# A change to a kernel

A Trainium2 kernel in Tile for eight cores. Each change is traced through the code before it is run; then its result is given, and at the end why.

## The reference

~~~python
import numpy as np
import jax
import jax.numpy as jnp
def _softmax(x, axis=-1):
    return jax.nn.softmax(x, axis=axis)
def _gelu(x):
    return jax.nn.gelu(x, approximate=True)
def _silu(x):
    return jax.nn.silu(x)
def _sigmoid(x):
    return jax.nn.sigmoid(x)
def _layernorm(x, axis=-1, eps=1e-05):
    m = jnp.mean(x, axis=axis, keepdims=True)
    v = jnp.var(x, axis=axis, keepdims=True)
    return (x - m) / jnp.sqrt(v + eps)
def _scatter_add(tgt, idx, src, axis=0):
    return tgt.at[idx].add(src)
def _segment_sum(src, seg, n):
    return jax.ops.segment_sum(src, seg, n)
kernel_name = 'mk_adj_preln_d1_adj_r2_e95156'
def setup_float32(seed: int=0):
    np.random.seed(seed)
    _w = jnp.asarray
    def _rec_inputs():
        import jax
        import jax.numpy as jnp
        _gk = jax.random.key(0)
        x = -0.0005207 + 1.001 * jax.random.normal(jax.random.fold_in(_gk, 1), (4096, 128), jnp.float32)
        _w = (1.0 + jnp.arange(4096, dtype=jnp.float32)) ** (-0.5)
        _w = _w / _w.mean()
        _pij = jnp.clip(0.000488281 * _w[:, None] * _w[None, :], 0.0, 1.0)
        _a = jax.random.uniform(jax.random.fold_in(_gk, 2), (4096, 4096)) < _pij
        _a = jnp.logical_or(_a, jnp.eye(4096, dtype=bool))
        _af = _a.astype(jnp.float32)
        _af = _af * jax.random.uniform(jax.random.fold_in(_gk, 3), (4096, 4096), jnp.float32, 0.05, 1)
        adj = _af
        return (x, adj)
    x, adj = _rec_inputs()
    def _L0_gnn_setup():
        import jax, jax.numpy as jnp
        import numpy as np
        N = 4096
        D = 128
        L = 3
        def _cxin_conv(x, a, eps, W, b):
            ax = a @ x
            h = ax + (1.0 + eps[0]) * ax
            for i in range(L):
                h = jax.nn.relu(h @ W[i].T + b[i])
            return h
        key = jax.random.key(0)
        ks = jax.random.split(key, 8)
        s = 1.0 / np.sqrt(D)
        return {'x1': jax.random.normal(ks[0], (N, D), jnp.float32), 'x2': jax.random.normal(ks[1], (N, D), jnp.float32), 'G1': jax.random.uniform(ks[2], (N, N), jnp.float32), 'G2': jax.random.uniform(ks[3], (N, N), jnp.float32), 'eps1': jnp.zeros((1,), jnp.float32), 'eps2': jnp.zeros((1,), jnp.float32), 'W1': jax.random.normal(ks[4], (L, D, D), jnp.float32) * s, 'b1': jnp.zeros((L, D), jnp.float32), 'W2': jax.random.normal(ks[5], (L, D, D), jnp.float32) * s, 'b2': jnp.zeros((L, D), jnp.float32), 'Wm': jax.random.normal(ks[6], (D, 2 * D), jnp.float32) * (1.0 / np.sqrt(2 * D)), 'bm': jnp.zeros((D,), jnp.float32)}
    _L0_gnn_all = _L0_gnn_setup()
    _L0_gnn_in = {k: v for k, v in _L0_gnn_all.items() if k in ('x2', 'eps1', 'eps2', 'W1', 'b1', 'W2', 'b2', 'Wm', 'bm')}
    del _L0_gnn_all
    return {'x': x, 'adj': adj, 'L0_gnn_x2': _L0_gnn_in['x2'], 'L0_gnn_eps1': _L0_gnn_in['eps1'], 'L0_gnn_eps2': _L0_gnn_in['eps2'], 'L0_gnn_W1': _L0_gnn_in['W1'], 'L0_gnn_b1': _L0_gnn_in['b1'], 'L0_gnn_W2': _L0_gnn_in['W2'], 'L0_gnn_b2': _L0_gnn_in['b2'], 'L0_gnn_Wm': _L0_gnn_in['Wm'], 'L0_gnn_bm': _L0_gnn_in['bm']}
def reference_float32(x, adj, L0_gnn_x2, L0_gnn_eps1, L0_gnn_eps2, L0_gnn_W1, L0_gnn_b1, L0_gnn_W2, L0_gnn_b2, L0_gnn_Wm, L0_gnn_bm):
    import jax
    import jax.numpy as jnp
    def _L0_gnn_ref(x1, x2, G1, G2, eps1, eps2, W1, b1, W2, b2, Wm, bm):
        import jax, jax.numpy as jnp
        import numpy as np
        N = 4096
        D = 128
        L = 3
        def _cxin_conv(x, a, eps, W, b):
            ax = a @ x
            h = ax + (1.0 + eps[0]) * ax
            for i in range(L):
                h = jax.nn.relu(h @ W[i].T + b[i])
            return h
        out1 = _cxin_conv(x1, G1, eps1, W1, b1)
        out2 = _cxin_conv(x2, G2, eps2, W2, b2)
        merged = jnp.concatenate((out1, out2), axis=1)
        return merged @ Wm.T + bm
    h = jnp.maximum(_layernorm(x, axis=-1), 0.0)
    x = x + _L0_gnn_ref(h, L0_gnn_x2, adj, adj, L0_gnn_eps1, L0_gnn_eps2, L0_gnn_W1, L0_gnn_b1, L0_gnn_W2, L0_gnn_b2, L0_gnn_Wm, L0_gnn_bm)
    return x
_drawn_inputs = setup_float32
def setup_float32(seed=0):
    import zlib
    import numpy as np
    out = dict(_drawn_inputs(seed))
    spreads = {'L0_gnn_b1': (0.0, 0.1), 'L0_gnn_b2': (0.0, 0.1), 'L0_gnn_bm': (0.0, 0.1)}
    factors = {}
    for name, (base, spread) in spreads.items():
        noise = np.random.default_rng([zlib.crc32(name.encode()), seed]).standard_normal(out[name].shape)
        drawn = base * np.exp(spread * noise) if base else spread * noise
        out[name] = jnp.asarray(drawn.astype(out[name].dtype))
    for name, factor in factors.items():
        out[name] = (out[name] * factor).astype(out[name].dtype)
    return out
def setup_inputs():
    return {k: jnp.asarray(v).astype(jnp.bfloat16) for k, v in setup_float32(0).items()}
def reference(**inputs):
    out = reference_float32(**{k: v.astype(jnp.float32) for k, v in inputs.items()})
    return jax.tree.map(lambda v: v.astype(jnp.bfloat16), out)
~~~

## The kernel

This version passes the check below.

~~~python
from contextlib import ExitStack
import concourse.bass as bass
from concourse import mybir
from concourse.libnrt import get_dma_mask_from_physical
from concourse.replica_groups import logical_to_physical_core_id
from concourse.masks import make_identity
BF = mybir.dt.bfloat16
F32 = mybir.dt.float32
ALU = mybir.AluOpType
ACTF = mybir.ActivationFunctionType
ENG = mybir.EngineType
KT = 16
R = 512
H = 2048
WARM = 6
CHUNKS = [(0, 2, 128), (256, 2, 128)]
def input_shard_spec():
    return {
        "adj": (None, "hbm"),
        "x": ("hbm", None),
        "L0_gnn_x2": ("hbm", None),
    }
def kernel(tc, ins, outs):
    nc = tc.nc
    x, adj, x2 = ins["x"], ins["adj"], ins["L0_gnn_x2"]
    W = [ins["L0_gnn_W1"], ins["L0_gnn_W2"]]
    B = [ins["L0_gnn_b1"], ins["L0_gnn_b2"]]
    EPS = [ins["L0_gnn_eps1"], ins["L0_gnn_eps2"]]
    Wm, bm = ins["L0_gnn_Wm"], ins["L0_gnn_bm"]
    out = outs[0]
    n_ = [t_ * p_ for _, t_, p_ in CHUNKS]
    with ExitStack() as es:
        sb = es.enter_context(tc.tile_pool(name="sb", bufs=1))
        ps = es.enter_context(tc.tile_pool(name="ps", bufs=1, space=bass.MemoryType.PSUM))
        es.enter_context(tc.manual_schedule())
        def st(shape, dt, name):
            return sb.tile(shape, dt, name=name, tag=name)
        def pt(shape, dt, name, tag, bufs):
            return ps.tile(shape, dt, name=name, tag=tag, bufs=bufs)
        xg = [st([128, 4, 128], BF, f"xg{g}") for g in range(4)]
        x2t = [st([128, 1, 1024], BF, f"x2t{h}") for h in range(2)]
        def rows(t, k0, n):
            return t[k0 * 128:(k0 + n) * 128, :].rearrange("(k p) d -> p k d", p=128)
        wr = [st([128, 3, 128], BF, f"wr{b}") for b in range(2)]
        wmr = st([128, 256], BF, "wmr")
        sm = st([6, 128], BF, "sm")
        bmr = st([1, 128], BF, "bmr")
        epsb = st([128, 2], BF, "epsb")
        xres = [st([p_, t_, 128], BF, f"xres{ch}") for ch, (_, t_, p_) in enumerate(CHUNKS)]
        nc.sync.dma_start(out=xg[0][:], in_=rows(x, 0, 4))
        w0r = st([128, 128], BF, "w0r")
        nc.scalar.dma_start(out=w0r[:], in_=W[1][0])
        nc.scalar.preload_act_table(ACTF.Sqrt)
        ident = st([128, 128], BF, "ident")
        make_identity(nc, ident[:])
        for b in (1, 0):
            nc.gpsimd.dma_start(out=epsb[:, b:b + 1], in_=EPS[b][:].partition_broadcast(128))
        def xload(g, i):
            nc.gpsimd.dma_start(out=xg[g][:, 2 * i:2 * i + 2], in_=rows(x, 4 * g + 2 * i, 2))
        xload(1, 0)
        gpid = nc.gpsimd.partition_id()
        for b in range(2):
            nc.gpsimd.dma_start(out=sm[3 * b:3 * b + 3, :], in_=B[b][:, :])
        nc.gpsimd.remote_dma_hostgen_rebase()
        order = [("t", 0), (0, 0, 2), (0, 2, 2), (1, 0, 4), (0, 4, 4), (1, 4, 4), ("t", 1), (0, 8, 4), (0, 12, 4),
                 (1, 8, 4), (1, 12, 4)]
        at = {pc_: st([128, pc_[2], R], BF, f"at{pc_[0]}_{pc_[1]}") for pc_ in order if len(pc_) == 3}
        for arm in tc.SwitchCoreId([ENG.SP], n=256):
            rank = arm.logical % 8
            g, p = rank // 2, rank % 2
            for pc_ in order:
                if pc_[0] == "t":
                    nc.sync.dma_start_transpose(out=x2t[pc_[1]][:], in_=x2[pc_[1] * 1024:(pc_[1] + 1) * 1024, :])
                else:
                    s, k0, nk = pc_
                    off = H * (p if s else 1 - p) + R * g
                    nc.sync.dma_start_transpose(out=at[pc_][:], in_=adj[off:off + R, k0 * 128:(k0 + nk) * 128])
        pace = st([1, 8], BF, "pace")
        def after(i, pc_):
            nc.gpsimd.tensor_copy(out=pace[0:1, i:i + 1], in_=at[pc_][0:1, 0, 0:1])
        def wload(b):
            nc.gpsimd.dma_start(out=wr[b][:], in_=W[b][:, :, :].rearrange("l o i -> (l o) i").rearrange(
                "(p r) i -> p r i", r=3))
        after(0, (0, 0, 2))
        xload(1, 1)
        after(1, (0, 2, 2))
        xload(2, 0)
        after(2, (1, 0, 4))
        xload(2, 1)
        after(3, (0, 4, 4))
        xload(3, 0)
        after(4, (1, 4, 4))
        xload(3, 1)
        nc.gpsimd.tensor_copy(out=pace[0:1, 5:6], in_=x2t[1][0:1, 0, 0:1])
        wload(0)
        after(6, (0, 8, 4))
        wload(1)
        after(7, (0, 12, 4))
        nc.gpsimd.dma_start(out=wmr[:], in_=Wm[:, :])
        nc.gpsimd.dma_start(out=bmr[:], in_=bm[:].rearrange("(o d) -> o d", o=1))
        for ch, (r0, t_, p_) in enumerate(CHUNKS):
            nc.gpsimd.dma_start(out=xres[ch][:], in_=x[bass.ds((gpid // 2) * R + r0, t_ * p_), :].rearrange(
                "(p t) d -> p t d", t=t_))
        def atk(s, k):
            for (s_, k0, nk), t in at.items():
                if s_ == s and k0 <= k < k0 + nk:
                    return t[:, k - k0, :]
        junk = st([128, 512], BF, "junk")
        nc.vector.memset(junk[:], 0.0)
        ones = st([1, 128], BF, "ones")
        nc.vector.memset(ones[:], 1.0)
        lneps = st([128, 1], F32, "lneps")
        nc.vector.memset(lneps[:], 1e-5)
        wp = pt([128, 512], F32, "warm", "mlp", 2)
        for _ in range(WARM):
            nc.tensor.matmul(wp[:], lhsT=junk[:, 0:128], rhs=junk[:], start=True, stop=True)
        hg = [st([128, 4, 128], BF, f"hg{g}") for g in range(4)]
        rs_, mv_ = {}, {}
        def stats(g):
            xv = xg[g]
            stt = st([128, 4, 6], F32, f"stt{g}")
            mv = st([128, 4, 2], F32, f"mv{g}")
            rs = st([128, 4], F32, f"rs{g}")
            for k in range(4):
                nc.vector.bn_stats(out=stt[:, k, :], in_=xv[:, k, :])
            for k in range(4):
                nc.vector.bn_aggr(out=mv[:, k, :], in_=stt[:, k, :])
            nc.scalar.activation(out=rs[:], in_=mv[:, :, 1], func=ACTF.Sqrt, bias=lneps[:])
            rs_[g], mv_[g] = rs, mv
        def norm(g):
            xv, rs, mv = xg[g], rs_[g], mv_[g]
            nc.vector.reciprocal(rs[:], rs[:])
            nb = st([128, 4], F32, f"nb{g}")
            nc.vector.scalar_tensor_tensor(out=nb[:], in0=mv[:, :, 0], scalar=-1.0, in1=rs[:], op0=ALU.mult, op1=ALU.mult)
            for k in range(2):
                nc.vector.tensor_scalar(hg[g][:, k, :], xv[:, k, :], rs[:, k:k + 1], nb[:, k:k + 1],
                                        op0=ALU.mult, op1=ALU.add)
            nc.vector.tensor_scalar(hg[g][:, 0:2, :], hg[g][:, 0:2, :], 0.0, None, op0=ALU.max)
            for k in range(2, 4):
                nc.scalar.activation(out=hg[g][:, k, :], in_=xv[:, k, :], func=ACTF.Relu,
                                     bias=nb[:, k:k + 1], scale=rs[:, k:k + 1])
        x2s = [st([128, 4, 128], BF, f"x2s{g}") for g in range(4)]
        esc = st([128, 2], F32, "esc")
        w0t = st([128, 128], BF, "w0t")
        def start():
            p = pt([128, 128], BF, "pw0", "mlp", 2)
            nc.tensor.transpose(p[:], w0r[:], ident[:])
            nc.scalar.activation(out=w0t[:], in_=p[:], func=ACTF.Copy)
            nc.scalar.activation(out=esc[:], in_=epsb[:], func=ACTF.Copy, bias=2.0)
        def flip(g):
            p = pt([128, 4, 128], F32, f"px{g}", "mlp", 2)
            for k in range(4):
                j = (4 * (g % 2) + k) * 128
                nc.tensor.matmul(p[:, k, :], lhsT=x2t[g // 2][:, 0, j:j + 128], rhs=w0t[:], start=True, stop=True)
            nc.scalar.activation(out=x2s[g][:], in_=p[:], func=ACTF.Copy, scale=esc[:, 1:2])
        stat = [[hg[k // 4][:, k % 4, :] for k in range(KT)], [x2s[k // 4][:, k % 4, :] for k in range(KT)]]
        acc = {}
        def main(s, b, ks, chunks=None):
            chunks = [(0, R)] if s == 0 else [(r0, n_[i]) for i, (r0, _, _) in enumerate(CHUNKS) if chunks in (None, i)]
            for r0, n in chunks:
                if (s, r0, b) not in acc:
                    acc[s, r0, b] = pt([128, n], F32, f"acc{s}{r0}{b}", f"acc{s}{r0}{b}", 1)
            for k in ks:
                for r0, n in chunks:
                    nc.tensor.matmul(acc[s, r0, b][:], lhsT=stat[b][k], rhs=atk(s, k)[:, r0:r0 + n],
                                     start=(k == 0), stop=(k == KT - 1))
        wt = st([128, 2, 3, 128], BF, "wt")
        wmt = st([128, 2, 128], BF, "wmt")
        bias = st([128, 6], F32, "bias")
        def weights(b):
            p = pt([128, 6, 128], BF, f"pw{b}", "mlp", 2)
            for r in range(3):
                nc.tensor.transpose(p[:, r, :], wr[b][:, r, :], ident[:])
            if b:
                for h in range(2):
                    nc.tensor.transpose(p[:, 3 + h, :], wmr[:, h * 128:(h + 1) * 128], ident[:])
                nc.tensor.transpose(p[:, 5, 0:6], sm[:, :], ident[0:6, 0:6])
            nc.vector.tensor_copy(out=wt[:, b].rearrange("q l o -> q (l o)").rearrange("q (p r) -> q r p", r=3), in_=p[:, 0:3, :])
            if b:
                nc.vector.tensor_copy(out=wmt[:], in_=p[:, 3:5, :])
                nc.vector.tensor_copy(out=bias[:], in_=p[:, 5, 0:6])
            else:
                nc.vector.tensor_scalar(wt[:, b, 0, :], wt[:, b, 0, :], esc[:, b:b + 1], None, op0=ALU.mult)
        part = [st([128, 2, 256], BF, f"part{h}") for h in range(2)]
        own = [st([128, n], BF, f"own{ch}") for ch, n in enumerate(n_)]
        def send_out(b):
            for h in range(2):
                dst, src = part[h][:, b, :], acc[0, 0, b][:, h * 256:(h + 1) * 256]
                if b == 0:
                    nc.scalar.activation(out=dst, in_=src, func=ACTF.Copy)
                else:
                    nc.vector.tensor_copy(out=dst, in_=src)
        start()
        stats(0)
        flip(0)
        norm(0)
        main(0, 1, range(0, 2))
        main(0, 0, range(0, 2))
        flip(1)
        main(0, 1, range(2, 4))
        main(0, 0, range(2, 4))
        main(1, 1, range(0, 4))
        main(1, 0, range(0, 4))
        stats(1)
        norm(1)
        main(0, 1, range(4, 8))
        main(0, 0, range(4, 8))
        stats(2)
        norm(2)
        main(1, 1, range(4, 8))
        main(1, 0, range(4, 8))
        flip(2)
        flip(3)
        main(0, 0, range(8, 12))
        main(0, 1, range(8, 12))
        stats(3)
        norm(3)
        for b in (1, 0):
            main(0, b, range(12, 16))
            send_out(b)
        weights(0)
        main(1, 1, range(8, 12))
        main(1, 0, range(8, 12))
        weights(1)
        recv = [st([128, 2, 256], BF, f"recv{h}") for h in range(2)]
        gat = [st([p_, 8, t_, 128], BF, f"gat{ch}") for ch, (_, t_, p_) in enumerate(CHUNKS)]
        osb = [st([p_, t_, 128], BF, f"osb{ch}") for ch, (_, t_, p_) in enumerate(CHUNKS)]
        with tc.collective(replica_groups=[list(range(8))],
                           shared_outs=[t[:] for t in (*recv, *gat)], sems=2 + len(CHUNKS)) as cc:
            for arm in tc.SwitchCoreId([ENG.Pool], n=256):
                base, rank, node = arm.logical - arm.logical % 8, arm.logical % 8, arm.node_id_4
                p0 = logical_to_physical_core_id(base + (rank ^ 1), node)
                for ch in range(2):
                    cc.remote_dma(recv[ch][:], part[ch][:], remote_sem=cc.sems[ch], pid=p0 % 8,
                                  routing_id=arm.pa.rid,
                                  dma_engine_mask=get_dma_mask_from_physical(int(arm) % 128, p0))
            for ch in range(2):
                cc.wait_inc(cc.sems[ch], 16, acquire=[recv[ch][:]])
            def evac(b, t, src, bi):
                if b == 0:
                    nc.scalar.activation(out=t, in_=src, func=ACTF.Relu, bias=bi)
                else:
                    nc.vector.tensor_scalar(t, src, bi, 0.0, op0=ALU.add, op1=ALU.max)
            cur = {}
            def own_out(ch):
                nc.scalar.activation(out=own[ch][:], in_=acc[1, CHUNKS[ch][0], 0][:], func=ACTF.Copy)
            def tile(ch, l, b):
                return pt([128, n_[ch]], F32, f"pm{ch}{l}{b}", f"acc00{b}" if ch else "mlp", 1 if ch else 2)
            def recv_in(ch):
                nc.tensor.matmul(acc[1, CHUNKS[ch][0], 1][:], lhsT=ident[:], rhs=recv[ch][:, 1, :], start=False, stop=False)
                pm = tile(ch, 0, 0)
                nc.tensor.matmul(pm[:], lhsT=wt[:, 0, 0, :], rhs=recv[ch][:, 0, :], start=True, stop=False)
                nc.tensor.matmul(pm[:], lhsT=wt[:, 0, 0, :], rhs=own[ch][:], start=False, stop=True)
                h_out(ch, 0, 0, pm)
            def h_out(ch, l, b, pm):
                t = st([128, n_[ch]], BF, f"h{ch}{l}{b}")
                evac(b, t[:], pm[:], bias[:, 3 * b + l:3 * b + l + 1])
                cur[ch, b] = t[:]
            def first(ch):
                h_out(ch, 0, 1, acc[1, CHUNKS[ch][0], 1])
            def layer(ch, l):
                for b in (1, 0):
                    pm = tile(ch, l, b)
                    nc.tensor.matmul(pm[:], lhsT=wt[:, b, l, :], rhs=cur[ch, b], start=True, stop=True)
                    h_out(ch, l, b, pm)
            pf = {}
            def residual(ch):
                for t in range(CHUNKS[ch][1]):
                    p = pt([128, 128], F32, f"pf{ch}{t}", f"acc1{CHUNKS[ch][0]}{t}", 1)
                    nc.tensor.matmul(p[:], lhsT=ident[:], rhs=xres[ch][:, t, :], start=True, stop=False)
                    nc.tensor.matmul(p[:], lhsT=ones[:], rhs=bmr[:], start=False, stop=False)
                    pf[ch, t] = p
            def final(ch):
                t_ = CHUNKS[ch][1]
                for t in range(t_):
                    for b in (1, 0):
                        lt = cur[ch, b].rearrange("q (p t) -> q t p", t=t_)[:, t, :]
                        nc.tensor.matmul(pf[ch, t][:], lhsT=lt, rhs=wmt[:, b, :], start=False, stop=(b == 0))
                for t in range(t_):
                    if ch == 0 or t:
                        nc.scalar.activation(out=osb[ch][:, t, :], in_=pf[ch, t][:], func=ACTF.Copy)
                    else:
                        nc.vector.tensor_copy(out=osb[ch][:, t, :], in_=pf[ch, t][:])
            main(1, 0, range(12, KT), 0)
            own_out(0)
            main(1, 1, range(12, 15), 0)
            main(1, 0, range(12, KT), 1)
            own_out(1)
            recv_in(0)
            main(1, 1, range(15, KT), 0)
            first(0)
            main(1, 1, range(12, 14), 1)
            layer(0, 1)
            recv_in(1)
            main(1, 1, range(14, KT), 1)
            first(1)
            residual(0)
            layer(0, 2)
            layer(1, 1)
            final(0)
            residual(1)
            layer(1, 2)
            final(1)
            for arm in tc.SwitchCoreId([ENG.Pool, ENG.SP], n=256):
                base, rank, node = arm.logical - arm.logical % 8, arm.logical % 8, arm.node_id_4
                p0 = logical_to_physical_core_id(base, node)
                if rank == 0:
                    me = int(arm) % 128
                    tot = sum(bin(get_dma_mask_from_physical(
                        logical_to_physical_core_id(base + k, node), me)).count("1") for k in range(1, 8))
                    def blocks(ch):
                        r0, t_, p_ = CHUNKS[ch]
                        return out[:, :].rearrange("(k r) d -> k r d", k=8)[:, r0:r0 + t_ * p_, :].rearrange(
                            "k (p t) d -> p k (t d)", t=t_)
                    for ch in range(2):
                        nc.sync.dma_start(out=blocks(ch)[:, 0], in_=osb[ch][:].rearrange("p t d -> p (t d)"))
                    for ch in range(2):
                        cc.wait_inc(cc.sems[2 + ch], tot, acquire=[gat[ch][:]])
                        nc.sync.dma_start(out=blocks(ch)[:, 1:8], in_=gat[ch][:, 1:8].rearrange("p k t d -> p k (t d)"))
                else:
                    for ch in range(len(CHUNKS)):
                        cc.remote_dma(
                            gat[ch][:, 4 * (rank % 2) + rank // 2], osb[ch][:], remote_sem=cc.sems[2 + ch],
                            pid=p0 % 8, routing_id=arm.pa.rid,
                            dma_engine_mask=get_dma_mask_from_physical(int(arm) % 128, p0))
~~~

## The check

Each version is built for the chip and then run in the instruction-level simulator with its race detector on. The run must end, and the outputs must be finite and agree with the reference within bounds. A version can fail by a data race, a semaphore race, a deadlock, NaN or inf, wrong values, a read of memory that it has not written, or a refusal by the build. The simulator fills memory that was never written with NaN and refuses most reads of bytes that still belong to an earlier tile. Tile gives a tile its slot at its first write; tiles of one tag take their slots in the order in which the code first writes them, while other ready work may be reordered; a deadlock over slots is found when the kernel is built. The race detector takes semaphore waits and drains, with what follows from them, as order. Queue order serves between TensorE's matmuls and transposes, except in the row-tile case below; on another engine it does not order a compute instruction's write after an earlier compute instruction's read, whatever the distance. It also counts as data races, when nothing orders them, two engines on one PSUM bank and 32-partition quadrant, reads included; two matmuls from different row tiles of one tiling mode into one bank and quadrant; and two Pool instructions in which different Q7 cores both read or both write the same 16 partitions, the cores being counted from each operand's start partition. A wait on an engine's compute instruction covers its earlier compute instructions. Most reads of SBUF or PSUM bytes last written under another tensor's name are refused, padding included.

## Change 1, to the kernel above

~~~diff
--- before.py
+++ after.py
@@ -12,7 +12,7 @@
 KT = 16
 R = 512
 H = 2048
-WARM = 6
+WARM = 12
 CHUNKS = [(0, 2, 128), (256, 2, 128)]
 def input_shard_spec():
     return {
@@ -41,15 +41,16 @@
         x2t = [st([128, 1, 1024], BF, f"x2t{h}") for h in range(2)]
         def rows(t, k0, n):
             return t[k0 * 128:(k0 + n) * 128, :].rearrange("(k p) d -> p k d", p=128)
-        wr = [st([128, 3, 128], BF, f"wr{b}") for b in range(2)]
+        wr = [st([128, 3 - b, 128], BF, f"wr{b}") for b in range(2)]
         wmr = st([128, 256], BF, "wmr")
         sm = st([6, 128], BF, "sm")
-        bmr = st([1, 128], BF, "bmr")
+        bmz = st([128, 128], BF, "bmz")
         epsb = st([128, 2], BF, "epsb")
         xres = [st([p_, t_, 128], BF, f"xres{ch}") for ch, (_, t_, p_) in enumerate(CHUNKS)]
         nc.sync.dma_start(out=xg[0][:], in_=rows(x, 0, 4))
         w0r = st([128, 128], BF, "w0r")
         nc.scalar.dma_start(out=w0r[:], in_=W[1][0])
+        nc.scalar.dma_start(out=wr[0][:], in_=W[0][:, :, :].rearrange("l o i -> (l o) i").rearrange("(p r) i -> p r i", r=3))
         nc.scalar.preload_act_table(ACTF.Sqrt)
         ident = st([128, 128], BF, "ident")
         make_identity(nc, ident[:])
@@ -58,11 +59,12 @@
         def xload(g, i):
             nc.gpsimd.dma_start(out=xg[g][:, 2 * i:2 * i + 2], in_=rows(x, 4 * g + 2 * i, 2))
         xload(1, 0)
+        nc.gpsimd.dma_start(out=wr[1][:], in_=W[1][1:3, :, :].rearrange("l o i -> (l o) i").rearrange("(p r) i -> p r i", r=2))
         gpid = nc.gpsimd.partition_id()
         for b in range(2):
             nc.gpsimd.dma_start(out=sm[3 * b:3 * b + 3, :], in_=B[b][:, :])
         nc.gpsimd.remote_dma_hostgen_rebase()
-        order = [("t", 0), (0, 0, 2), (0, 2, 2), (1, 0, 4), (0, 4, 4), (1, 4, 4), ("t", 1), (0, 8, 4), (0, 12, 4),
+        order = [("t", 0), (0, 0, 2), (0, 2, 2), (1, 0, 4), (0, 4, 4), (1, 4, 4), ("t", 1), (0, 8, 2), (0, 10, 2), (0, 12, 4),
                  (1, 8, 4), (1, 12, 4)]
         at = {pc_: st([128, pc_[2], R], BF, f"at{pc_[0]}_{pc_[1]}") for pc_ in order if len(pc_) == 3}
         for arm in tc.SwitchCoreId([ENG.SP], n=256):
@@ -78,11 +80,9 @@
         pace = st([1, 8], BF, "pace")
         def after(i, pc_):
             nc.gpsimd.tensor_copy(out=pace[0:1, i:i + 1], in_=at[pc_][0:1, 0, 0:1])
-        def wload(b):
-            nc.gpsimd.dma_start(out=wr[b][:], in_=W[b][:, :, :].rearrange("l o i -> (l o) i").rearrange(
-                "(p r) i -> p r i", r=3))
         after(0, (0, 0, 2))
         xload(1, 1)
+        nc.gpsimd.dma_start(out=wmr[:], in_=Wm[:, :])
         after(1, (0, 2, 2))
         xload(2, 0)
         after(2, (1, 0, 4))
@@ -91,29 +91,30 @@
         xload(3, 0)
         after(4, (1, 4, 4))
         xload(3, 1)
-        nc.gpsimd.tensor_copy(out=pace[0:1, 5:6], in_=x2t[1][0:1, 0, 0:1])
-        wload(0)
-        after(6, (0, 8, 4))
-        wload(1)
-        after(7, (0, 12, 4))
-        nc.gpsimd.dma_start(out=wmr[:], in_=Wm[:, :])
-        nc.gpsimd.dma_start(out=bmr[:], in_=bm[:].rearrange("(o d) -> o d", o=1))
+        after(5, (0, 10, 2))
+        nc.gpsimd.dma_start(out=bmz[0:1, :], in_=bm[:].rearrange("(o d) -> o d", o=1))
         for ch, (r0, t_, p_) in enumerate(CHUNKS):
             nc.gpsimd.dma_start(out=xres[ch][:], in_=x[bass.ds((gpid // 2) * R + r0, t_ * p_), :].rearrange(
                 "(p t) d -> p t d", t=t_))
+            if ch == 0:
+                after(6, (0, 12, 4))
         def atk(s, k):
             for (s_, k0, nk), t in at.items():
                 if s_ == s and k0 <= k < k0 + nk:
                     return t[:, k - k0, :]
         junk = st([128, 512], BF, "junk")
         nc.vector.memset(junk[:], 0.0)
-        ones = st([1, 128], BF, "ones")
-        nc.vector.memset(ones[:], 1.0)
+        ones = st([128, 128], BF, "ones")
+        nc.vector.memset(ones[:], 0.0)
+        nc.vector.memset(ones[0:1, :], 1.0)
+        nc.vector.memset(bmz[:], 0.0)
         lneps = st([128, 1], F32, "lneps")
         nc.vector.memset(lneps[:], 1e-5)
-        wp = pt([128, 512], F32, "warm", "mlp", 2)
-        for _ in range(WARM):
-            nc.tensor.matmul(wp[:], lhsT=junk[:, 0:128], rhs=junk[:], start=True, stop=True)
+        wp = pt([128, 256], F32, "warm", "acc12561", 1)
+        def ramp(n):
+            for _ in range(n):
+                nc.tensor.matmul(wp[:], lhsT=junk[:, 0:128], rhs=junk[:, 0:256], start=True, stop=True)
+        ramp(WARM)
         hg = [st([128, 4, 128], BF, f"hg{g}") for g in range(4)]
         rs_, mv_ = {}, {}
         def stats(g):
@@ -169,13 +170,14 @@
         bias = st([128, 6], F32, "bias")
         def weights(b):
             p = pt([128, 6, 128], BF, f"pw{b}", "mlp", 2)
-            for r in range(3):
+            n = 3 - b
+            for r in range(n):
                 nc.tensor.transpose(p[:, r, :], wr[b][:, r, :], ident[:])
             if b:
                 for h in range(2):
                     nc.tensor.transpose(p[:, 3 + h, :], wmr[:, h * 128:(h + 1) * 128], ident[:])
                 nc.tensor.transpose(p[:, 5, 0:6], sm[:, :], ident[0:6, 0:6])
-            nc.vector.tensor_copy(out=wt[:, b].rearrange("q l o -> q (l o)").rearrange("q (p r) -> q r p", r=3), in_=p[:, 0:3, :])
+            nc.vector.tensor_copy(out=wt[:, b, b:3].rearrange("q l o -> q (l o)").rearrange("q (p r) -> q r p", r=n), in_=p[:, 0:n, :])
             if b:
                 nc.vector.tensor_copy(out=wmt[:], in_=p[:, 3:5, :])
                 nc.vector.tensor_copy(out=bias[:], in_=p[:, 5, 0:6])
@@ -191,37 +193,40 @@
                 else:
                     nc.vector.tensor_copy(out=dst, in_=src)
         start()
+        ramp(2)
         stats(0)
         flip(0)
+        ramp(3)
         norm(0)
         main(0, 1, range(0, 2))
         main(0, 0, range(0, 2))
         flip(1)
         main(0, 1, range(2, 4))
         main(0, 0, range(2, 4))
+        weights(0)
+        stats(1)
+        norm(1)
         main(1, 1, range(0, 4))
         main(1, 0, range(0, 4))
-        stats(1)
-        norm(1)
         main(0, 1, range(4, 8))
         main(0, 0, range(4, 8))
         stats(2)
         norm(2)
+        weights(1)
         main(1, 1, range(4, 8))
         main(1, 0, range(4, 8))
         flip(2)
         flip(3)
-        main(0, 0, range(8, 12))
-        main(0, 1, range(8, 12))
+        for k in (8, 10):
+            main(0, 0, range(k, k + 2))
+            main(0, 1, range(k, k + 2))
         stats(3)
         norm(3)
         for b in (1, 0):
             main(0, b, range(12, 16))
             send_out(b)
-        weights(0)
         main(1, 1, range(8, 12))
         main(1, 0, range(8, 12))
-        weights(1)
         recv = [st([128, 2, 256], BF, f"recv{h}") for h in range(2)]
         gat = [st([p_, 8, t_, 128], BF, f"gat{ch}") for ch, (_, t_, p_) in enumerate(CHUNKS)]
         osb = [st([p_, t_, 128], BF, f"osb{ch}") for ch, (_, t_, p_) in enumerate(CHUNKS)]
@@ -248,27 +253,31 @@
                 return pt([128, n_[ch]], F32, f"pm{ch}{l}{b}", f"acc00{b}" if ch else "mlp", 1 if ch else 2)
             def recv_in(ch):
                 nc.tensor.matmul(acc[1, CHUNKS[ch][0], 1][:], lhsT=ident[:], rhs=recv[ch][:, 1, :], start=False, stop=False)
-                pm = tile(ch, 0, 0)
-                nc.tensor.matmul(pm[:], lhsT=wt[:, 0, 0, :], rhs=recv[ch][:, 0, :], start=True, stop=False)
-                nc.tensor.matmul(pm[:], lhsT=wt[:, 0, 0, :], rhs=own[ch][:], start=False, stop=True)
-                h_out(ch, 0, 0, pm)
             def h_out(ch, l, b, pm):
                 t = st([128, n_[ch]], BF, f"h{ch}{l}{b}")
                 evac(b, t[:], pm[:], bias[:, 3 * b + l:3 * b + l + 1])
                 cur[ch, b] = t[:]
-            def first(ch):
-                h_out(ch, 0, 1, acc[1, CHUNKS[ch][0], 1])
+            def first(ch, b):
+                if b:
+                    h_out(ch, 0, 1, acc[1, CHUNKS[ch][0], 1])
+                else:
+                    pm = tile(ch, 0, 0)
+                    nc.tensor.matmul(pm[:], lhsT=wt[:, 0, 0, :], rhs=recv[ch][:, 0, :], start=True, stop=False)
+                    nc.tensor.matmul(pm[:], lhsT=wt[:, 0, 0, :], rhs=own[ch][:], start=False, stop=True)
+                    h_out(ch, 0, 0, pm)
             def layer(ch, l):
                 for b in (1, 0):
                     pm = tile(ch, l, b)
                     nc.tensor.matmul(pm[:], lhsT=wt[:, b, l, :], rhs=cur[ch, b], start=True, stop=True)
-                    h_out(ch, l, b, pm)
+                    t = st([128, n_[ch]], BF, f"h{ch}{l}{b}")
+                    evac(b, t[:], pm[:], bias[:, 3 * b + l:3 * b + l + 1])
+                    cur[ch, b] = t[:]
             pf = {}
             def residual(ch):
                 for t in range(CHUNKS[ch][1]):
                     p = pt([128, 128], F32, f"pf{ch}{t}", f"acc1{CHUNKS[ch][0]}{t}", 1)
                     nc.tensor.matmul(p[:], lhsT=ident[:], rhs=xres[ch][:, t, :], start=True, stop=False)
-                    nc.tensor.matmul(p[:], lhsT=ones[:], rhs=bmr[:], start=False, stop=False)
+                    nc.tensor.matmul(p[:], lhsT=ones[:], rhs=bmz[:], start=False, stop=False)
                     pf[ch, t] = p
             def final(ch):
                 t_ = CHUNKS[ch][1]
@@ -284,21 +293,24 @@
             main(1, 0, range(12, KT), 0)
             own_out(0)
             main(1, 1, range(12, 15), 0)
-            main(1, 0, range(12, KT), 1)
-            own_out(1)
+            main(1, 0, range(12, 15), 1)
             recv_in(0)
             main(1, 1, range(15, KT), 0)
-            first(0)
+            first(0, 1)
+            first(0, 0)
+            main(1, 0, range(15, KT), 1)
+            own_out(1)
             main(1, 1, range(12, 14), 1)
             layer(0, 1)
             recv_in(1)
             main(1, 1, range(14, KT), 1)
-            first(1)
+            first(1, 1)
+            first(1, 0)
+            layer(0, 2)
             residual(0)
-            layer(0, 2)
             layer(1, 1)
+            residual(1)
             final(0)
-            residual(1)
             layer(1, 2)
             final(1)
             for arm in tc.SwitchCoreId([ENG.Pool, ENG.SP], n=256):
~~~

### Trace

**Step 1. The diff, hunk by hunk.**
- `WARM` goes from 6 to 12.
- `wr[1]` shrinks to [128, 2, 128]. `bmr` [1,128] becomes `bmz` [128,128]. The load of `wr[0]` moves to the ACT queue.
- `wr[1]` is loaded on Pool from `W[1][1:3]`. Piece `(0, 8, 4)` splits into `(0, 8, 2)` and `(0, 10, 2)`.
- `wload` is removed, and the `wmr` load moves up behind `after(0, ...)`.
- The pacing copies become `after(5, (0, 10, 2))` and `after(6, (0, 12, 4))`. `bm` is loaded into `bmz[0:1, :]`.
- `ones` becomes [128,128] with two memsets, and `bmz` gets a memset on VectorE.
- `wp` is [128,256] under tag `acc12561`. `ramp` is new.
- `weights(b)` uses 3 - b transposes and writes `wt[:, b, b:3]`.
- `weights(0)`, `weights(1)`, `stats(1)` and `norm(1)` move. Rows 8 to 11 go in two steps.
- `first` takes b, and branch 0's first layer leaves `recv_in`. `own_out(1)` and `residual` move.

**Step 2. Warm-up tile.** `wp` has tag `acc12561` with one buffer. Its writers are `ramp(12)`, `ramp(2)` and `ramp(3)`, all before the first write of `acc[1, 256, 1]`, which is in `main(1, 1, range(0, 4))`. The accumulator's `start=(k == 0)` overwrites, and both are TensorE work with full 128-row operands, so queue order serves. Nobody reads `wp`. PSUM tags remain `mlp` x2, `acc000`, `acc001`, `acc100`, `acc101`, `acc12560` and `acc12561`: 8 banks. It closes.

**Step 3. `wr[1]` and `weights(1)`.** `W[1][1:3]` flattens to 256 rows, and with r=2 partition p holds rows 2p and 2p+1. Transpose r puts row 2p+r in `p[:, r, p]`. The copy writes `wt[:, 1, 1:3]`, flat index 2p+r, viewed as `q r p`, from `p[:, 0:2, :]`. For p=0 these are rows 0 and 1 (layer 1), for p=64 rows 128 and 129 (layer 2), for p=127 rows 254 and 255. Is the unwritten `wt[:, 1, 0]` read? `layer` runs with l = 1 and 2 only, and branch 1's layer 0 goes through `w0t`. Likewise `p[:, 2, :]` is neither written nor read for b=1. For b=0 the slice `0:3` is the old one, and `esc` is written in `start()`, before the scaling. No fault here.

**Step 4. Slots of tag `mlp`.** First writes run: start's `pw0`, `px0`, `px1`, weights' `pw0`, `pw1`, `px2`, `px3`, then the `pm` tiles. `weights(0)` needs the slot of `px0`, which ACT evacuates in `flip(0)`. `pw1` needs that of `px1`, evacuated in `flip(1)`. `px2` needs that of weights' `pw0`, released by the VectorE copy and the code ahead of it. The producers of `wr`, `wmr` and `sm` are DMAs that wait for no TensorE work. There is no cycle.

**Step 5. Pieces and pacing.** `atk(0, 9)` finds `(0, 8, 2)` at index 1, and `atk(0, 11)` finds `(0, 10, 2)` at index 1. `pace` columns 0 to 6 fit in 8. Each `at` tile named in `after` exists in the new `order`. Total `at` bytes do not change.

**Step 6. `bmz`: which write is last?** The two writers, in code order, are:
- `nc.gpsimd.dma_start(out=bmz[0:1, :], in_=bm[:]...)`, placed after `after(5, (0, 10, 2))`;
- `nc.vector.memset(bmz[:], 0.0)`, placed later, after the `ones` memsets.

They overlap on partition 0, columns 0 to 127. Could the different queues run the memset first? Tile derives write-after-write dependences from the order in which the instructions are traced, so the memset waits for the DMA's semaphore. That removes a race and fixes the order: row 0 receives `bm`, then all 128 rows become zero. No later line writes `bmz`; its one other use is `rhs=bmz[:]` in `residual`.

**Step 7. Can that wait deadlock?** VectorE's memset of `bmz` waits for a Pool DMA that stands behind `after(0)` to `after(5)` and the `xload`s. The pacing copies wait for SP transposes into `at`, which read only DRAM inputs into fresh tiles. The `xload`s fill fresh `xg` tiles. Neither depends on VectorE, so the memset only comes late; then `lneps`, `stats(0)` and the rest follow. It is slow, not stuck.

**Step 8. What the zero does.** In `residual`, `matmul(p, lhsT=ones, rhs=bmz)` computes, per output, the sum over 128 partitions of `ones[k] * bmz[k]`. `ones` is 1.0 on row 0 and 0 elsewhere, since its second memset comes after its first. With `bmz` all zero the product is 0 for every column and for t = 0 and 1 in both chunks. No other line adds `bm`. The output is therefore x plus `merged @ Wm.T`, without `bm`.

Size: the setup replaces zero `bm` by `0.1 * noise`, so each column is shifted in all 4096 rows by about 0.1, the largest of 128 columns near 0.25. The output's spread is around 1 to 2 for most rows (x about 1, the merged term about the same). That is several percent, well beyond bf16 rounding. The exact bound is not printed.

**Step 9. The tail.** `first(0, 0)` reads `recv[0][:, 0, :]` after `cc.wait_inc(...)` and `own[0]` after `own_out(0)`. `own_out(1)` follows `main(1, 0, range(15, KT), 1)`, so that sum is complete. `recv_in(0)` adds to `acc[1, 0, 1]` with `start=False` before k = 15 and before `first(0, 1)` reads. `residual(0)` takes `acc100` and `acc101` after `own_out(0)` and `first(0, 1)`. `residual(1)` takes `acc12560` and `acc12561` after `own_out(1)` and `first(1, 1)`. Chunk 1's `tile` uses `acc000` and `acc001`, already evacuated by `send_out(0)` and `send_out(1)`. `layer` inlines the body of `h_out` unchanged.

**Step 10. Forecast.** The slots, the weight layout and the tail hold. The finding is step 6: the memset of `bmz` follows the load on every schedule and erases `bm`. It raises no race, no NaN and no unwritten read, so the run should end with finite outputs shifted by the missing output bias. The remaining doubt is whether the bound is loose enough to swallow a shift of 0.1.

Verdict before the run: it gives wrong values (chance of passing: 5 in 100).

### Result

The version gave wrong values.

~~~text
AssertionError: relative error 8.024952e-02 > 2e-2
assert 0.08024951814419204 < 0.02
~~~

## Trying a fix

Step 6 found this fault. The relative error 8.024952e-02 against the bound 2e-2 is the scale that step 8 expects when `bm` is missing: `nc.vector.memset(bmz[:], 0.0)` must precede the load into `bmz[0:1, :]`, with rows 1 to 127 still zeroed.

~~~diff
--- before.py
+++ after.py
@@ -93,4 +93,5 @@
         xload(3, 1)
         after(5, (0, 10, 2))
+        nc.vector.memset(bmz[:], 0.0)
         nc.gpsimd.dma_start(out=bmz[0:1, :], in_=bm[:].rearrange("(o d) -> o d", o=1))
         for ch, (r0, t_, p_) in enumerate(CHUNKS):
@@ -108,5 +109,4 @@
         nc.vector.memset(ones[:], 0.0)
         nc.vector.memset(ones[0:1, :], 1.0)
-        nc.vector.memset(bmz[:], 0.0)
         lneps = st([128, 1], F32, "lneps")
         nc.vector.memset(lneps[:], 1e-5)
~~~

With the memset traced first, the load waits for it, and row 0 keeps `bm` while rows 1 to 127 stay zero. The product with `ones` is then `bm` in every output row. The memset becomes VectorE's first own work and waits for nothing, so the Pool queue cannot be held in a cycle. No tile, slot or semaphore count changes. The remaining risk is a second value fault hidden under the missing bias, which seems small. Chance of passing: 95 in 100.

The patched version passed the check.

The pass confirms that the order of the two writes to `bmz` was the whole value fault: no second one showed within the bound of 0.02. It does not show how the patched version behaves on a chip, where it was not run. The patch cures the fault and gives up nothing of the change; the zeroed rows and the widened `ones` stay. The load now waits for a memset that itself waits for nothing.

## Why change 1 failed

Tile builds the write-after-write dependence between overlapping writes to one tile in the order in which the code writes them, whichever queues they run on; the later write in the code is the one that stays. Before the change `bmr[:]` had one writer, the load, so there was no order to get wrong. A chip would compute the same wrong output, since the order is fixed by the program (not run).

The trace in hindsight. The forecast was right, and by the real cause. Step 6 decided it by asking which of two ordered writes to `bmz` comes last; step 8 carried the zero through `ones` to the output. Both hold.

The slot order of `mlp`, the eight banks, the row map of `wr[1]` and the seven `pace` columns recount correctly. Step 8's output spread of "around 1 to 2" and "several percent" were estimates, and the measured error of about 8 percent agrees with the second. The doubt left open in step 10, whether the bound would swallow the shift, is settled: it does not. The failing run also ended with finite values and reported no race. The patched version passes with the slot, layout and tail changes kept, so those suspicions stay closed in the simulator.

To carry over. When a one-row operand is widened to a zero-padded tile, check that a clearing memset that covers the live row stands in the code before that row's load: dependence tracking keeps the written order, even when that order erases the data.
